# A change to a kernel

A Trainium2 kernel in raw Bass. Each change is traced through the code before it is run; then its result is given, and at the end why.

## The inputs

From the reference program:

~~~python
kernel_name = 'mk_xattn_ffn_d2_seqx_r8_d462a8'
~~~

The reference program's inputs, by name, type and shape:

~~~text
x: float32 [16, 128, 128]
ctx_1024: float32 [16, 128, 128]
L0_xattn_WQ: float32 [128, 128]
L0_xattn_WK: float32 [128, 128]
L0_xattn_WV: float32 [128, 128]
L0_xattn_WO: float32 [128, 128]
L0_xattn_bO: float32 [128]
L0_ffn_rw1: float32 [128, 128]
L0_ffn_rb1: float32 [128]
L0_ffn_rw2: float32 [128, 8]
L0_ffn_rb2: float32 [8]
L0_ffn_ew1: float32 [8, 128, 256]
L0_ffn_eb1: float32 [8, 256]
L0_ffn_ew2: float32 [8, 256, 128]
L0_ffn_eb2: float32 [8, 128]
L1_xattn_Wq: float32 [128, 128]
L1_xattn_bq: float32 [128]
L1_xattn_Wk: float32 [128, 128]
L1_xattn_bk: float32 [128]
L1_xattn_Wv: float32 [128, 128]
L1_xattn_bv: float32 [128]
L1_xattn_Wo: float32 [128, 128]
L1_xattn_bo: float32 [128]
L1_ffn_sim_matrix: float32 [128, 16]
L1_ffn_gates: float32 [16]
L1_ffn_q_proj: float32 [16, 128, 128]
L1_ffn_k_proj: float32 [16, 128, 128]
L1_ffn_v_proj: float32 [16, 128, 128]
L1_ffn_o_proj: float32 [16, 128, 128]
~~~

## The kernel

This version passes the check below. Parts that the changes do not touch are left out, as marked.

~~~python
import concourse.bass as bass
from concourse import mybir
from contextlib import ExitStack
import numpy as np
F32, F32R, BF16 = mybir.dt.float32, mybir.dt.float32r, mybir.dt.bfloat16
ALU = mybir.AluOpType
ACT = mybir.ActivationFunctionType
AX = mybir.AxisListType
B, S, D = 16, 128, 128
H, HD = 16, 8
KD = 4
QUADS, PER = 4, 4
SLOTS = 32
NEGMAX = 24
E0, H0 = 8, 256
HC = H0 // 128
E1 = 16
G, GT = 4, 4
GW = GT * S
EPS = 1e-5
TINY = 1e-24
SCALE = HD ** -0.5
SCALE1 = D ** -0.5
def r2(ap):
    return ap.bitcast(F32)
class Core:
    def __init__(self, nc, ctx):
        self.nc, self.ctx, self.phases = nc, ctx, 0
        self.bank = [ctx.enter_context(nc.psum_tensor(f"bank{i}", [128, 512], F32)) for i in range(8)]
        self.rooms, self.ew_place, self.proj_place = ExitStack(), ExitStack(), ExitStack()
        self.x = self.sb("x_res", [128, B, D])
    def sb(self, name, shape, dt=F32):
        return self.ctx.enter_context(self.nc.sbuf_tensor(name, shape, dt))
    def room(self):
        self.rooms.close()
        return lambda *what: self.at(self.rooms, *what)
    def at(self, stack, name, shape, dt=F32):
        return stack.enter_context(self.nc.sbuf_tensor(f"{name}_{self.phases}", shape, dt))
    def sem(self, name):
        one = self.nc.alloc_semaphore(name=name)
        self.sems.append(one)
        return one
    def phase(self, build, a):
        self.sems = []
        self.phases += 1
        PASSED.append(self.sem(f"passed{self.phases}"))
        build(self.nc, self, a)
        self.nc.clear_and_free_semaphores(self.sems)
        self.nc.all_engine_barrier()
def chain(eng, sem):
    count = [0]
    def link(ins):
        count[0] += 1
        ins.then_inc(sem, 1)
        eng.wait_ge(sem, count[0])
    return link
PASSED = []
def stand(eng, sem, value):
    eng.wait_ge(sem, value)
    eng.sem_inc(PASSED[-1], 1)
def setup(nc, k, a):
    sb, sem = k.sb, k.sem
# ... lines 63 to 70 left out
    k.wrows = nc.dram_tensor("wrows", (G, E1, GW), F32).ap()
# ... lines 72 to 116 left out
    k.weights_in = [nc.alloc_semaphore(name=f"weights_in{n}") for n in range(2)]
# ... lines 118 to 126 left out
        def _(sp):
            for dst, src in loads:
                sp.dma_start(dst, src).then_inc(s_load, 16)
            sp.wait_ge(s_load, 16 * len(loads))
        @block.gpsimd
        def _(pool):
            pool.memset(k.ones[:], 1.0).then_inc(s_pool, 1)
            pool.memset(k.mhalf[:], -0.5).then_inc(s_pool, 1)
            pool.wait_ge(s_pool, 2)
        @block.vector
        def _(dve):
            dve.wait_ge(s_load, 16 * len(loads))
            dve.tensor_copy(k.identr[:], k.ident[:]).then_inc(s_c, 1)
            dve.tensor_copy(k.identb[:], k.ident[:]).then_inc(s_c, 1)
            dve.tensor_copy(k.mask_qk[:], k.mask1[:].unsqueeze(1).broadcast_to([128, PER, S])).then_inc(s_c, 1)
            dve.wait_ge(s_c, 3)
ZEROED = 10
def zero_pads(pool, k, done):
    for n in range(2):
        pool.memset(r2(k.kpad[n][:]), 0.0).then_inc(done, 1)
        pool.memset(r2(k.qpad[n][:]), 0.0).then_inc(done, 1)
        pool.memset(k.vaug[n][:], 0.0).then_inc(done, 1)
    pool.wait_ge(done, 6)
    for n in range(2):
        pool.memset(r2(k.kpad[n][:, :, NEGMAX:NEGMAX + 2]), 1.0).then_inc(done, 1)
        pool.memset(k.vaug[n][:, :, HD], 1.0).then_inc(done, 1)
    pool.wait_ge(done, ZEROED)
def attention_room(k):
    sb = k.room()
# ... lines 156 to 161 left out
    k.qraw = sb("qraw", [128, 2, D])
    k.kvraw = sb("kvraw", [128, 2, 2 * D])
    k.pve = sb("pve", [128, 2, QUADS * S])
    k.rt = sb("rope_tmp", [128, 2, 2, D])
    k.kd = [sb(f"kd{n}", [128, QUADS, S], F32R) for n in range(KD)]
    k.q1 = [sb(f"q1{n}", [128, QUADS, S], F32R) for n in range(2)]
    k.q2 = [sb(f"q2{n}", [128, QUADS, S], F32R) for n in range(2)]
    k.pt = [sb(f"pt{n}", [128, PER, S]) for n in range(QUADS)]
    k.negm = sb("negm", [128, 2, H])
    k.rden = sb("rden", [128, 2, H])
def ffn_room(k, n):
    k.rooms.close()
    k.ew_place.close()
    if n:
        k.proj_place.close()
        k.p1l = [k.at(k.proj_place, f"proj_low{m}", [128, E1, 128], F32R) for m in range(3)]
    else:
        k.ew1l = k.at(k.ew_place, "ew1_low", [128, E0, H0], F32R)
        k.ew2l = k.at(k.ew_place, "ew2_low", [128, E0, HC, D], F32R)
    sb = k.room()
    k.tn, k.tT = sb("t", [128, B, D]), sb("tT", [128, B, S])
    k.stat16, k.mv16, k.rstd16 = sb("stat16", [128, B, 6]), sb("mv16", [128, B, 2]), sb("rstd16", [128, B])
    k.wT, k.wpad = (sb(s, w, F32 if n else F32R) for s, w in (("wT", [128, B * S]), ("wpad", [128, B, 128])))
    k.lg, k.ex, k.sel, k.tmp, k.best = (sb(s, [128, B, E1]) for s in ("logits", "ex", "chosen", "tmp", "best"))
    k.top, k.rn = sb("top", [128, 3, B]), sb("rn", [128, 2, B])
    depth = Z1 if n else 4
    k.hw = [sb(f"hw{m}", [128, GW]) for m in range(2)]
    k.zh, k.zl = ([sb(f"{s}{m}", [128, GW], F32R) for m in range(depth)] for s in ("z_high", "z_low"))
    if n:
        k.p1h = [sb(f"proj_high{m}", [128, E1, 128], F32R) for m in range(4)]
        k.p1l.append(sb("proj_low3", [128, E1, 128], F32R))
        k.wb = [sb(f"wb{m}", [128, GW]) for m in range(RING)]
        k.oh, k.ol = sb("o_high", [128, GW], F32R), sb("o_low", [128, GW], F32R)
        k.pT, k.vt, k.probs = (sb(s, [128, GW]) for s in ("probsT", "v_rows", "probs"))
        k.scaled = [sb(f"scaled{m}", [128, OQ, D]) for m in range(2)]
        k.side = sb("side", [128, GT, D])
        k.qkv = [sb(f"qkv{m}", [128, GW]) for m in range(3)]
        k.nm4 = sb("nm4", [128, 3, GT])
        k.wo16 = sb("w_over_den", [128, 2, GT, E1])
    else:
        k.ew1h, k.ew2h = sb("ew1_high", [128, E0, H0], F32R), sb("ew2_high", [128, E0, HC, D], F32R)
        k.th, k.tl = sb("tT_high", [128, B, S], F32R), sb("tT_low", [128, B, S], F32R)
        k.silu = sb("router_silu", [128, G, GW])
        k.hs, k.yT = [sb(f"hs{m}", [128, GW]) for m in range(2)], sb("yT", [128, GW])
def attention(nc, k, a, n):
    rope = n == 1
    attention_room(k)
    ctxT = a["ctxT"]
    IN, TK, TQ, SC, ST, PV = k.bank[0], k.bank[1], k.bank[2], k.bank[3:5], k.bank[5:7], k.bank[7]
    sem = lambda s: k.sem(f"L{n}_{s}")
    (xn_r, kv_r, kvc_r, xt_r, xtc_r, q_r, qc_r, kpad_r, ktr_r, kd_r, qpad_r, qtr_r, q1_r, vaug_r,
     s_r, max_r, slot_r, rez_r, q2tr_r, q2_r, st_r, exp_r, prob_r, pv_r, pvc_r, otr_r, on_r, ot_r, otc_r, op_r,
     res_r, var_r, rstd_r, kspin_r, khi_r, qspin_r, qhi_r, den_r, slot0_r, stat_r, bias_r, bo_r, qbias_r) = map(sem, (
        "xn", "kv", "kv_copied", "xT", "xT_copied", "q", "q_copied", "kpad", "k_turned", "kd",
        "qpad", "q_turned", "q1", "vaug", "scores", "max", "slots", "rezeroed", "q2_turned", "q2",
        "scoresT", "exp", "probs", "pv", "pv_copied", "pv_turned", "o", "oT", "oT_copied", "outproj",
        "residual", "var", "rstd", "k_spun", "k_high", "q_spun", "q_high", "den", "slot0", "stat",
        "k_bias", "x_bias", "q_bias"))
    kexp_r = [sem(f"kexp{m}") for m in range(2)]
    pads_zero = sem("pads_zero")
    kexp_zero, q2exp_zero = ([sem(f"{s}{m}_zero") for m in range(2)] for s in ("kexp", "q2exp"))
    ctx_in = [sem(f"ctx_in{m}") for m in range(2)]
    q2exp_r = [sem(f"q2exp{m}") for m in range(2)]
    if n:
        prob_r = exp_r
    def early(b, by=2):
        return isinstance(b, int) and b < by
    def steps(eng, step):
        for b in range(-1, KD):
            step(b, b % KD)
        with eng.Fori(1, B // KD - 1) as i:
            for m in range(KD):
                step(i * KD + m, m)
        for b in range(B - KD, B + 2):
            step(b, b % KD)
    def isin(b):
        return not isinstance(b, int) or 0 <= b < B
    with nc.Block() as block:
        @block.sync
        def _(sp):
            def load_ctx(b, par):
                if not early(b):
                    stand(sp, kv_r, b - 1)
                sp.dma_start(k.ctxc[:, par, :], ctxT[:, bass.ds(b * S, S)]).then_inc(ctx_in[par], 16)
            def apart(dst, src, done):
                for j in range(PER):
                    rows = slice(SLOTS * j, SLOTS * (j + 1))
                    sp.dma_start(r2(dst[rows, :, j, :]), r2(src[rows, :, :])).then_inc(done, 16)
            def step(b, m):
                par, p, pp = m % 2, b + 1, 1 - m % 2
                if n == 0 and isinstance(b, int):
                    for dst, src, done in k.load_at.get(b, ()):
                        sp.dma_start(dst, src).then_inc(done, 16)
# ... lines 255 to 273 left out
        def _(pool):
            def step(b, m):
# ... lines 276 to 278 left out
                if isin(s):
                    stand(pool, q2tr_r, s + 1)
                    pool.memset(r2(k.qpad[pp][:, :, NEGMAX:NEGMAX + 2]), 0.0).then_inc(rez_r, 1)
                if isin(b):
                    if not early(b):
# ... lines 284 to 292 left out
                if isin(p):
# ... lines 294 to 301 left out
                    split(pool, k.qpad[pp], src, (0, 1), 2, qhi_r, p, qpad_r)
                if isin(s) and n == 0:
                    for q in range(QUADS):
                        stand(pool, exp_r, QUADS * s + q + 1)
                        pool.affine_select(out=k.pt[q][:], in_=k.pt[q][:], compare_op=ALU.is_ge, fill=0.0, base=0,
                                           pattern=[[0, PER], [1, S]], channel_multiplier=-1).then_inc(prob_r, 1)
                if isinstance(b, int) and b == -1:
                    pool.memset(r2(k.q2exp[0][:]), 0.0).then_inc(q2exp_zero[0], 1)
            zero_pads(pool, k, pads_zero)
            rstd(pool, k, 0, 0, var_r, rstd_r)
            steps(pool, step)
        @block.scalar
        def _(act):
            def exps(s, quads):
                for q in quads:
                    act.wait_ge(st_r, QUADS * s + q + 1)
                    if not early(s, 1):
                        act.wait_ge(pv_r, QUADS * (s - 1) + q + 1)
                    act.activation(k.pt[q][:], ST[q % 2][:], ACT.Exp, scale=SCALE).then_inc(exp_r, 1)
            def step(b, m):
                par, p, pp, s, t = m % 2, b + 1, 1 - m % 2, b - 1, b - 2
                if isin(p):
                    act.wait_ge(kv_r, p + 1)
                    act.wait_ge(xt_r, p + 1)
                    if not early(p):
                        act.wait_ge(kpad_r, 2 * (p - 1))
                        act.wait_ge(vaug_r, p - 1)
                    act.activation(k.kvraw[:, pp, :], IN[:, 0:256], ACT.Copy).then_inc(kvc_r, 1)
                    if not early(p):
                        act.wait_ge(q_r, p - 1)
                    act.activation(k.xnT[:, pp, :], IN[:, 384:512], ACT.Copy).then_inc(xtc_r, 1)
                if isin(t):
                    act.wait_ge(pv_r, QUADS * (t + 1))
                    if not early(t):
                        act.wait_ge(otr_r, t - 1)
                    act.activation(k.pve[:, par, :], PV[:], ACT.Copy).then_inc(pvc_r, 1)
                if isin(p):
                    act.wait_ge(q_r, p + 1)
                    if not early(p):
                        act.wait_ge(qpad_r, 2 * (p - 1))
                    act.activation(k.qraw[:, pp, :], IN[:, 256:384], ACT.Copy).then_inc(qc_r, 1)
                    act.wait_ge(ktr_r, p + 1)
                    if not early(p, KD):
                        act.wait_ge(st_r, QUADS * (p - KD + 1))
                        act.wait_ge(kexp_r[pp], 32 * (p - pp))
                    act.activation(k.kd[(m + 1) % KD][:], TK[:], ACT.Copy).then_inc(kd_r, 1)
                if isin(s):
                    exps(s, (0, 1))
                if isin(t):
                    act.wait_ge(ot_r, t + 1)
                    if not early(t):
                        act.wait_ge(op_r, t - 1)
                    act.activation(k.ot[:, par, :], IN[:, 0:128], ACT.Copy).then_inc(otc_r, 1)
                if isin(s):
                    exps(s, (2, 3))
                if isin(b):
                    act.wait_ge(q2tr_r, b + 1)
                    if not early(b):
                        act.wait_ge(q2exp_r[par], 32 * (b - par))
                    act.activation(k.q2[par][:], TK[:], ACT.Copy).then_inc(q2_r, 1)
                if isin(p):
                    act.wait_ge(qtr_r, p + 1)
                    if not early(p):
                        act.wait_ge(s_r, QUADS * (p - 1))
                    act.activation(k.q1[pp][:], TQ[:], ACT.Copy).then_inc(q1_r, 1)
            steps(act, step)
        @block.vector
        def _(dve):
            def maxima(b, par, quads):
                for q in quads:
                    dve.wait_ge(s_r, QUADS * b + q + 1)
                    dve.tensor_reduce(k.negm[:, par, PER * q:PER * q + PER],
                                      SC[q % 2][:].rearrange("p (h s) -> p h s", s=S), AX.X, ALU.max,
                                      negate=True).then_inc(max_r, 1)
            def step(b, m):
# ... lines 377 to 402 left out
                if isin(b):
# ... lines 404 to 408 left out
                    dve.wait_ge(slot0_r, b + 1)
                    dve.tensor_tensor(slot[:, :, 1], k.negm[:, par, :], r2(slot[:, :, 0]), ALU.subtract)\
                       .then_inc(slot_r, 1)
                if isin(p + 1):
                    normed(dve, k, p + 1, par, k.xn[:, par, :], rstd_r, xn_r, xt_r, b + 1)
                if isin(t):
# ... lines 415 to 417 left out
                    dve.tensor_tensor(xt, IN[:, 128:256], xt, ALU.add).then_inc(res_r, 1)
                if isinstance(b, int) and b == -1:
                    dve.memset(r2(k.kexp[1][:]), 0.0).then_inc(kexp_zero[1], 1)
                if isinstance(b, int) and b == 0:
                    dve.memset(r2(k.q2exp[1][:]), 0.0).then_inc(q2exp_zero[1], 1)
            if n:
                dve.wait_ge(k.weights_in[0], 16 * k.weight_loads[0])
            moments(dve, k, 0, 0, stat_r, var_r)
            dve.memset(r2(k.kexp[0][:]), 0.0).then_inc(kexp_zero[0], 1)
            normed(dve, k, 0, 0, k.xn[:, 0, :], rstd_r, xn_r, None, 0)
            steps(dve, step)
# ... lines 429 to 432 left out
                def pass1(quads):
                    for q in quads:
                        if not early(QUADS * b + q):
                            pe.wait_ge(max_r, QUADS * b + q - 1)
                        if n == 0:
                            pe.matmul(SC[q % 2][:], k.identb[:], k.mask_qk[:], start=True, stop=False,
                                      skip_group_check=True)
                        pe.matmul(SC[q % 2][:], k.q1[par][:, q, :], k.kexp[par][:, q, :, :], start=n == 1,
                                  stop=True, skip_group_check=n == 0).then_inc(s_r, 1)
                def pass2(quads):
                    for q in quads:
                        if not early(QUADS * s + q):
                            pe.wait_ge(exp_r, QUADS * s + q - 1)
                        pe.matmul(ST[q % 2][:], k.kd[(m - 1) % KD][:, q, :], k.q2exp[pp][:, q, :, :], start=True,
                                  stop=True).then_inc(st_r, 1)
# ... lines 448 to 516 left out
def turn(pe, bank, pad, identr, done):
    for q in range(QUADS):
        mm = pe.matmul(bank[:, q * S:q * S + S], pad[:, PER * q:PER * q + PER, :], identr[:], start=True, stop=True)
    mm.then_inc(done, 1)
def split(eng, pad, src, hi, lo, first, count, done):
    s3 = src.rearrange("p (h d) -> p h d", d=HD)
    at = lambda n: pad[:, :, n * HD:n * HD + HD]
    slots = pad[:].rearrange("p h (s d) -> p h s d", d=HD)[:, :, hi[0]:hi[1] + 1:hi[1] - hi[0], :]
    eng.tensor_copy(slots, s3.unsqueeze(2).broadcast_to([128, H, 2, HD])).then_inc(first, 1)
    stand(eng, first, count + 1)
    eng.tensor_tensor(at(lo), s3, r2(at(hi[0])), ALU.subtract).then_inc(done, 2)
def spin(eng, k, src, which, sem, count):
    t1, t2 = k.rt[:, which, 0, :], k.rt[:, which, 1, :]
# ... lines 530 to 542 left out
def tile_of(t, b):
    return t[:, b, :] if isinstance(b, int) else t[:, bass.ds(b, 1), :].rearrange("p a d -> p (a d)")
def rstd(pool, k, b, par, var_r, rstd_r):
    stand(pool, var_r, b + 1)
    pool.tensor_scalar(k.rstd[:, par, :], k.mv[:, par, 1:2], EPS, None, ALU.add).then_inc(rstd_r, 1)
    pool.wait_ge(rstd_r, 2 * b + 1)
    pool.tensor_tensor(k.rstd[:, par, :], k.rstd[:, par, :], k.mhalf[:, 0:1], ALU.pow).then_inc(rstd_r, 1)
def moments(dve, k, b, par, stat_r, var_r):
    dve.bn_stats(k.stat[:, par, :], tile_of(k.x, b)).then_inc(stat_r, 1)
    stand(dve, stat_r, b + 1)
    dve.bn_aggr(k.mv[:, par, :], k.stat[:, par, :]).then_inc(var_r, 1)
def normed(dve, k, b, par, out, rstd_r, xn_r, used, used_at):
    dve.wait_ge(rstd_r, 2 * (b + 1))
    if used is not None and not (isinstance(b, int) and b < 2):
        dve.wait_ge(used, used_at)
    dve.tensor_scalar(out, tile_of(k.x, b), k.mv[:, par, 0:1], k.rstd[:, par, :],
                      ALU.subtract, ALU.mult).then_inc(xn_r, 1)
def after(eng, sem, value):
    if not (isinstance(value, int) and value <= 0):
        eng.wait_ge(sem, value)
def halves(k, n):
    return list(zip(k.p1, k.p1h, k.p1l)) if n else [(k.ew1, k.ew1h, k.ew1l), (k.ew2, k.ew2h, k.ew2l)]
def route(nc, k, n):
    ffn_room(k, n)
# ... lines 567 to 572 left out
    E = E1 if n else E0
    TR, HR, LG = k.bank[0:4], (k.bank[4], k.bank[5], k.bank[7]), k.bank[6]
# ... lines 575 to 580 left out
    with nc.Block() as block:
        @block.sync
        def _(sp):
            if n:
                for g in range(G):
                    sp.wait_ge(out_r, g + 1)
                    sp.dma_start(k.wrows[g], k.wT[0:E1, g * GW:(g + 1) * GW]).then_inc(rows_r, 16)
                sp.wait_ge(rows_r, 16 * G)
        @block.gpsimd
        def _(pool):
# ... lines 591 to 598 left out
            if n:
# ... lines 600 to 606 left out
                pool.tensor_tensor(k.sn[:], k.sim[:], k.nrm[:, 1, :], ALU.mult).then_inc(sn_r, 1)
            for i, (whole, high, low) in enumerate(weights):
                pool.wait_ge(high_r, i + 1)
                pool.tensor_tensor(low[:], whole[:], r2(high[:]), ALU.subtract).then_inc(low_r, 1)
            if n == 0:
                for g in range(G):
                    pool.wait_ge(th_r, g + 1)
                    pool.tensor_tensor(group(k.tl, g), group(k.tT, g), r2(group(k.th, g)), ALU.subtract).then_inc(tl_r, 1)
        @block.vector
        def _(dve):
# ... lines 617 to 619 left out
            def stats(g):
                for b in range(g * GT, (g + 1) * GT):
                    dve.bn_stats(k.stat16[:, b, :], k.x[:, b, :]).then_inc(stat_r, 1)
                for b in range(g * GT, (g + 1) * GT):
                    dve.wait_ge(stat_r, b + 1)
                    dve.bn_aggr(k.mv16[:, b, :], k.stat16[:, b, :]).then_inc(mv_r, 1)
            def norm(g):
                dve.wait_ge(mv_r, GT * (g + 1))
                dve.wait_ge(rstd_r, g + 1)
                for b in range(g * GT, (g + 1) * GT):
                    dve.tensor_scalar(k.tn[:, b, :], k.x[:, b, :], k.mv16[:, b, 0:1], k.rstd16[:, b:b + 1],
                                      ALU.subtract, ALU.mult).then_inc(t_r, 1)
            stats(0)
            for g in range(1, G):
                stats(g)
                norm(g - 1)
            norm(G - 1)
            dve.memset(k.wpad[:] if n else r2(k.wpad[:]), 0.0).then_inc(pad_r, 1)
            if n == 0:
                rows = lambda first: k.ident[:, first:first + E].unsqueeze(2).broadcast_to([128, E, 128])
# ... lines 640 to 652 left out
            if n:
                dve.wait_ge(rn_r, 1)
                link(dve.tensor_tensor(lg, raw, wide(k.rn[:, 0, :]), ALU.mult))
                link(dve.tensor_tensor(lg, lg, k.sig[:].unsqueeze(1).broadcast_to([128, B, E]), ALU.subtract))
            else:
                link(dve.tensor_tensor(lg, raw, k.rb2[:].unsqueeze(1).broadcast_to([128, B, E]), ALU.add))
# ... lines 659 to 673 left out
            if n:
# ... lines 675 to 680 left out
                top = k.rn[:, 1, :]
            dve.tensor_tensor(ex, lg, wide(top), ALU.subtract).then_inc(for_exp, 1)
            dve.wait_ge(exped, 1)
            link(dve.tensor_tensor(ex, ex, sel, ALU.mult))
# ... lines 685 to 690 left out
            else:
                link(dve.tensor_copy(k.wpad[:, :, 0:E], ex))
                dve.tensor_tensor(k.wpad[:, :, E:2 * E], ex, r2(k.wpad[:, :, 0:E]), ALU.subtract).then_inc(wpad_r, 1)
        @block.scalar
        def _(act):
            act.wait_ge(k.weights_in[n], 16 * k.weight_loads[n])
            for whole, high, _ in weights:
                act.activation(high[:], whole[:], ACT.Copy).then_inc(high_r, 1)
            if n:
                act.wait_ge(sq_r, 1)
                act.activation(k.sig[:], k.gates[:], ACT.Exp, scale=-1.0).then_inc(gate_r, 1)
            for g in range(G):
                act.wait_ge(tt_r, GT * (g + 1))
                act.activation(flat(group(k.tT, g)), TR[g][:], ACT.Copy).then_inc(ttc_r, 1)
            if n == 0:
                for g in range(G):
                    act.wait_ge(hr_r, g + 1)
                    act.activation(k.silu[:, g, :], HR[g % 3][:], ACT.Silu, bias=k.rb1[:]).then_inc(hrc_r, 1)
                for g in range(G):
                    act.activation(flat(group(k.th, g)), TR[g][:], ACT.Copy).then_inc(th_r, 1)
            act.wait_ge(for_exp, 1)
            act.activation(ex, ex, ACT.Exp).then_inc(exped, 1)
            for g in range(G):
                act.wait_ge(turned, g + 1)
                act.activation(k.wT[:, g * GW:(g + 1) * GW], TR[g][:], ACT.Copy).then_inc(out_r, 1)
        @block.tensor
        def _(pe):
            def logits(g):
                for t in range(GT):
                    b = g * GT + t
                    rows = k.silu[:, g, t * S:(t + 1) * S] if n == 0 else k.tT[:, b, :]
                    pe.wait_ge(hrc_r if n == 0 else ttc_r, g + 1)
                    if n:
                        pe.wait_ge(sn_r, 1)
                    pe.matmul(LG[:, b * E:(b + 1) * E], rows, k.sn[:] if n else k.rw2[:], start=True, stop=True)\
                      .then_inc(lg_r, 1)
            if n:
                pe.wait_ge(sq_r, 1)
                pe.matmul(LG[:, 0:E1], k.ones[:], k.sq[:], start=True, stop=True).then_inc(n2_r, 1)
            for g in range(G):
                for t in range(GT):
                    b = g * GT + t
                    pe.wait_ge(t_r, b + 1)
                    pe.transpose(TR[g][:, t * S:t * S + S], k.tn[:, b, :], k.ident[:]).then_inc(tt_r, 1)
            for g in range(G + 1):
                if n == 0 and g < G:
                    pe.wait_ge(ttc_r, g + 1)
                    after(pe, hrc_r, g - 2)
                    pe.matmul(HR[g % 3][:], k.rw1[:], flat(group(k.tT, g)), start=True, stop=True).then_inc(hr_r, 1)
                if g > 1:
                    logits(g - 2)
            logits(G - 1)
            pe.wait_ge(wpad_r, 1)
            if n == 0:
                pe.wait_ge(th_r, G)
            for g in range(G):
                for t in range(GT):
                    at = TR[g][:, t * S:t * S + S]
                    if n:
                        mm = pe.transpose(at, k.wpad[:, g * GT + t, :], k.ident[:])
                    else:
                        mm = pe.matmul(at, k.wpad[:, g * GT + t, :], k.identr[:], start=True, stop=True)
                mm.then_inc(turned, 1)
RING, Z1, AHEAD, OQ = 8, 6, 3, 4
ATTEND_AT = (1, 4, 8)
UNITS_AT = {e: ((1, e - 9),) for e in range(9, E1)} | {E1: ((1, 7), (1, 8))} | {e: ((2, e + 9),) for e in range(0, 7)}
LATE = tuple(UNITS_AT[e][0] for e in range(0, 7))
UNITS = GT * E1 // OQ
BY_ACT = (1, 3, 5, 9, 11, 13)
BY_DVE = tuple(u for u in range(UNITS) if u not in BY_ACT)
def three(pe, out, w, x, first, last):
    (wh, wl), (xh, xl) = w, x
    pe.matmul(out, wh, xh, start=first, stop=False)
    pe.matmul(out, wl, xh, start=False, stop=False)
    return pe.matmul(out, wh, xl, start=False, stop=last)
def experts0(nc, k):
    sem = lambda s: k.sem(f"X0_{s}")
    WB, U, Y, T = k.bank[0:2], k.bank[2:4], k.bank[4], k.bank[5]
    wb_r, u_r, silu_r, hw_r, high_r, low_r, down_r, y_r, yc_r, yt_r, res_r = map(sem, (
        "wB", "up", "silu", "weighted", "high", "low", "down", "y", "y_copied", "yT", "residual"))
    N = E0 * HC
    LAG, Z = 4, 4
    def groups(eng, body):
        body(0)
        with eng.Fori(1, G) as g:
            body(g)
        body(G)
    with nc.Block() as block:
        def low(eng, v):
            eng.tensor_tensor(k.zl[v % Z][:], k.hw[v % 2][:], r2(k.zh[v % Z][:]), ALU.subtract).then_inc(low_r, 1)
        @block.gpsimd
        def _(pool):
            with pool.Fori(0, G) as g:
                for v in range(N):
                    u = g * N + v
                    pool.wait_ge(high_r, u + 1)
                    low(pool, v)
        @block.vector
        def _(dve):
            def body(g):
                for v in range(N):
                    u = g * N + v
                    if v == LAG + 4 and not (isinstance(g, int) and g == 0):
                        dve.wait_ge(yt_r, g)
                        xg = k.x[:, bass.ds((g - 1) * GT, GT), :]
                        dve.tensor_tensor(xg, T[:].rearrange("p (t d) -> p t d", d=D), xg, ALU.add).then_inc(res_r, 1)
                    if isinstance(g, int) and g == G:
                        continue
                    e, c = v // HC, v % HC
                    if c == 0:
                        after(dve, wb_r, g * E0 + e + 1)
                    after(dve, silu_r, u + 1)
                    after(dve, low_r, u - 1)
                    dve.tensor_tensor(k.hw[c][:], k.hs[c][:], WB[e % 2][:], ALU.mult).then_inc(hw_r, 1)
            groups(dve, body)
        @block.scalar
        def _(act):
            def body(g):
                def high(u, v):
                    if isinstance(g, int) and u < 0:
                        return
                    act.wait_ge(hw_r, u + 1)
                    after(act, down_r, u + 1 - Z)
                    act.activation(k.zh[v % Z][:], k.hw[v % 2][:], ACT.Copy).then_inc(high_r, 1)
                for v in range(N):
                    u = g * N + v
                    if v == LAG and not (isinstance(g, int) and g == 0):
                        act.wait_ge(y_r, g)
                        act.activation(k.yT[:], Y[:], ACT.Copy).then_inc(yc_r, 1)
                    if not (isinstance(g, int) and g == G):
                        e, c = v // HC, v % HC
                        after(act, u_r, u + 1)
                        after(act, hw_r, u - 1)
                        act.activation(k.hs[c][:], U[c][:], ACT.Silu, bias=k.eb1[:, e, c:c + 1]).then_inc(silu_r, 1)
                    if not (isinstance(g, int) and g == G and v):
                        high(u - 1, (v - 1) % N)
            groups(act, body)
        @block.tensor
        def _(pe):
            def body(g):
                first, end = isinstance(g, int) and g == 0, isinstance(g, int) and g == G
                def down(v, u):
                    e, c = v // HC, v % HC
                    if v == 0:
                        if not first:
                            stand(pe, yc_r, g)
                        pe.matmul(Y[:], k.eb2[0:2 * E0, :], r2(k.wT[0:2 * E0, bass.ds(g * GW, GW)]), start=True, stop=False)
                    pe.wait_ge(low_r, u + 1)
                    three(pe, Y[:], (k.ew2h[:, e, c, :], k.ew2l[:, e, c, :]), (k.zh[v % Z][:], k.zl[v % Z][:]),
                          False, v == N - 1).then_inc(down_r, 1)
                for v in range(N):
                    u = g * N + v
                    e, c = v // HC, v % HC
                    if not end:
                        if c == 0:
                            after(pe, hw_r, u - 2)
                            pe.matmul(WB[e % 2][:], k.sel0[:, e, :], k.wT[:, bass.ds(g * GW, GW)], start=True,
                                      stop=True).then_inc(wb_r, 1)
                        after(pe, silu_r, u - 1)
                        at = slice(c * 128, (c + 1) * 128)
                        three(pe, U[c][:], (k.ew1h[:, e, at], k.ew1l[:, e, at]),
                              (k.th[:, bass.ds(g * GT, GT), :], k.tl[:, bass.ds(g * GT, GT), :]), True, True)\
                            .then_inc(u_r, 1)
                    if v < LAG and not first:
                        down(N - LAG + v, u - LAG)
                        if v == LAG - 1:
                            pe.wait_ge(down_r, g * N)
                            pe.sem_inc(y_r, 1)
                    if v >= LAG and not end:
                        down(v - LAG, u - LAG)
                    if v == LAG + 2 and not first:
                        pe.wait_ge(yc_r, g)
                        after(pe, res_r, g - 1)
                        for t in range(GT):
                            mm = pe.transpose(T[:, t * S:t * S + S], k.yT[:, t * S:t * S + S], k.ident[:])
                        mm.then_inc(yt_r, 1)
            groups(pe, body)
def experts1(nc, k, a):
    sem = lambda s: k.sem(f"X1_{s}")
    QKV, OUT, A, M = k.bank[0:3], k.bank[3:5] + k.bank[7:8], k.bank[5], k.bank[6]
    wb_r = [sem(f"wB{m}") for m in range(RING)]
    (z_r, high_r, low_r, used_r, qc_r, kc_r, vc_r, s_r, max_r, exp_r, den_r, wo_r, pt_r, ptc_r, vn_r, vnc_r, o_r,
     oh_r, ol_r, y_r, yd_r, chain_r, ya_r, side_r, sidechain_r, put_r, sent_r) = map(sem, (
        "weighted", "high", "low", "used", "q_copied", "k_copied", "v_copied", "scores", "max", "exp", "den",
        "w_over_den", "probsT", "probsT_copied", "v_turned", "v_rows", "o", "o_high", "o_low", "out", "out_by_dve",
        "out_chain", "out_by_act", "side", "side_chain", "put", "sent"))
    N, Z = E1, Z1
    tile = lambda x, t: x[:, t * S:t * S + S]
    split3 = lambda x: x.rearrange("p (t s) -> p t s", s=S)
    def units_of(mine, g, u):
        return len(mine) * g + sum(m < u for m in mine)
    def units_done(eng, n):
        g, u = divmod(n, UNITS)
        if u in BY_DVE:
            eng.wait_ge(yd_r, units_of(BY_DVE, g, u) + 1)
        else:
            eng.wait_ge(ya_r, units_of(BY_ACT, g, u) + 1)
    def steps(weigh, attend, unit, evacuate):
        for v in range(AHEAD):
            weigh(v)
        for g in range(G + 1):
            for e in range(N + 1):
                if g < G and e < N and g * N + e + AHEAD < G * N:
                    weigh(g * N + e + AHEAD)
                if g < G and e == N:
                    evacuate(g)
                if g and e in ATTEND_AT:
                    attend(g - 1, ATTEND_AT.index(e))
                for lag, u in UNITS_AT.get(e, ()):
                    if g >= lag:
                        unit(g - lag, u)
        for _, u in LATE:
            unit(G - 1, u)
    with nc.Block() as block:
        @block.sync
        def _(sp):
            def send(g):
                sp.wait_ge(put_r, GT * (g + 1))
                sp.dma_start(a["out"][:, g * GT:(g + 1) * GT, :], k.x[:, g * GT:(g + 1) * GT, :]).then_inc(sent_r, 16)
            for v in range(G * N):
                g, e = divmod(v, N)
                if v >= RING:
                    sp.wait_ge(z_r, v - RING + 1)
                sp.dma_start(k.wb[v % RING][:], k.wrows[g, e].partition_broadcast(128)).then_inc(wb_r[v % RING], 16)
                if e == N - 1 and g > 1:
                    send(g - 2)
            send(G - 2)
            send(G - 1)
            sp.wait_ge(sent_r, 16 * G)
        @block.gpsimd
        def _(pool):
            chained = [0]
            def weigh(v):
                pool.wait_ge(high_r, v + 1)
                after(pool, used_r, v + 1 - Z)
                pool.tensor_tensor(k.zl[v % Z][:], k.hw[v % 2][:], r2(k.zh[v % Z][:]), ALU.subtract).then_inc(low_r, 1)
            def unit(g, u):
                if u not in BY_ACT:
                    return
                t, q = divmod(u, GT)
                n = units_of(BY_ACT, g, u)
                fresh = all(m // GT != t for m in BY_ACT if m < u)
                pool.wait_ge(ya_r, n + 1)
                part = k.scaled[n % 2]
                side = k.side[:, t, :]
                if fresh:
                    after(pool, put_r, GT * (g - 1) + t + 1)
                for c in range(1 if fresh else 0, OQ):
                    after(pool, sidechain_r, chained[0])
                    before = part[:, 0, :] if fresh and c == 1 else side
                    pool.tensor_tensor(side, before, part[:, c, :], ALU.add).then_inc(sidechain_r, 1)
                    chained[0] += 1
                pool.wait_ge(sidechain_r, chained[0])
                pool.sem_inc(side_r, 1)
            def nothing(*_):
                return None
            steps(weigh, nothing, unit, nothing)
        @block.vector
        def _(dve):
            chained = [0]
            def weigh(v):
                g, e = divmod(v, N)
                dve.wait_ge(wb_r[v % RING], 16 * (v // RING + 1))
                after(dve, low_r, v - 1)
                src = k.tT[:, g * GT:(g + 1) * GT, :].rearrange("p t s -> p (t s)")
                dve.tensor_tensor(k.hw[v % 2][:], src, k.wb[v % RING][:], ALU.mult).then_inc(z_r, 1)
            def evacuate(g):
                dve.wait_ge(used_r, N * (g + 1))
                after(dve, s_r, g)
                dve.tensor_copy(k.qkv[1][:], QKV[1][:]).then_inc(kc_r, 1)
            def attend(g, stage):
                if stage == 0:
                    dve.wait_ge(s_r, g + 1)
                    dve.tensor_reduce(k.nm4[:, 0, :], split3(A[:]), AX.X, ALU.max, negate=True).then_inc(max_r, 1)
                if stage == 1:
                    dve.wait_ge(exp_r, GT * (g + 1))
                    dve.reciprocal(k.nm4[:, 2, :], k.nm4[:, 1, :]).then_inc(den_r, 1)
                    dve.wait_ge(den_r, g + 1)
                    after(dve, put_r, GT * (g - 1))
                    dve.tensor_tensor(k.wo16[:, g % 2], k.ex[:, g * GT:(g + 1) * GT, :],
                                      k.nm4[:, 2, :].unsqueeze(2).broadcast_to([128, GT, E1]), ALU.mult).then_inc(wo_r, 1)
                if stage == 2:
                    dve.wait_ge(oh_r, g + 1)
                    after(dve, y_r, UNITS * g)
                    dve.tensor_tensor(k.ol[:], A[:], r2(k.oh[:]), ALU.subtract).then_inc(ol_r, 1)
            def unit(g, u):
                t, q = divmod(u, GT)
                xt = k.x[:, g * GT + t, :]
                if u in BY_DVE:
                    dve.wait_ge(y_r, UNITS * g + u + 1)
                    dve.wait_ge(wo_r, g + 1)
                    for c in range(OQ):
                        after(dve, chain_r, chained[0])
                        e = OQ * q + c
                        dve.scalar_tensor_tensor(xt, tile(OUT[(UNITS * g + u) % 3], c), k.wo16[:, g % 2, t, e:e + 1], xt, ALU.mult, ALU.add)\
                           .then_inc(chain_r, 1)
                        chained[0] += 1
                    dve.wait_ge(chain_r, chained[0])
                    dve.sem_inc(yd_r, 1)
                if q == GT - 1:
                    dve.wait_ge(side_r, units_of(BY_ACT, g, u + 1))
                    dve.wait_ge(chain_r, chained[0])
                    dve.tensor_tensor(xt, xt, k.side[:, t, :], ALU.add).then_inc(put_r, 1)
            steps(weigh, attend, unit, evacuate)
        @block.scalar
        def _(act):
            def weigh(v):
                act.wait_ge(z_r, v + 1)
                after(act, used_r, v + 1 - Z)
                act.activation(k.zh[v % Z][:], k.hw[v % 2][:], ACT.Copy).then_inc(high_r, 1)
            def evacuate(g):
                act.wait_ge(used_r, N * (g + 1))
                after(act, s_r, g)
                act.activation(k.qkv[0][:], QKV[0][:], ACT.Copy, scale=SCALE1).then_inc(qc_r, 1)
                after(act, vn_r, g)
                act.activation(k.qkv[2][:], QKV[2][:], ACT.Copy).then_inc(vc_r, 1)
            def attend(g, stage):
                if stage == 0:
                    act.wait_ge(vn_r, g + 1)
                    after(act, o_r, g)
                    act.activation(k.vt[:], M[:], ACT.Copy).then_inc(vnc_r, 1)
                    act.wait_ge(max_r, g + 1)
                    for t in range(GT):
                        act.activation(tile(k.probs, t), tile(A, t), ACT.Exp, bias=k.nm4[:, 0, t:t + 1],
                                       accum_out=k.nm4[:, 1, t:t + 1]).then_inc(exp_r, 1)
                if stage == 1:
                    act.wait_ge(pt_r, g + 1)
                    act.activation(k.pT[:], M[:], ACT.Copy).then_inc(ptc_r, 1)
                if stage == 2:
                    act.wait_ge(o_r, g + 1)
                    after(act, y_r, UNITS * g)
                    act.activation(k.oh[:], A[:], ACT.Copy).then_inc(oh_r, 1)
            def unit(g, u):
                if u not in BY_ACT:
                    return
                t, q = divmod(u, GT)
                n = units_of(BY_ACT, g, u)
                act.wait_ge(y_r, UNITS * g + u + 1)
                act.wait_ge(wo_r, g + 1)
                after(act, side_r, n - 1)
                for c in range(OQ):
                    e = OQ * q + c
                    mm = act.activation(k.scaled[n % 2][:, c, :], tile(OUT[(UNITS * g + u) % 3], c), ACT.Identity,
                                        scale=k.wo16[:, g % 2, t, e:e + 1])
                mm.then_inc(ya_r, 1)
            steps(weigh, attend, unit, evacuate)
        @block.tensor
        def _(pe):
            def attend(g, stage):
                if stage == 0:
                    pe.wait_ge(qc_r, g + 1)
                    pe.wait_ge(kc_r, g + 1)
                    after(pe, ol_r, g)
                    for t in range(GT):
                        mm = pe.matmul(tile(A, t), tile(k.qkv[0], t), tile(k.qkv[1], t), start=True, stop=True)
                    mm.then_inc(s_r, 1)
                    pe.wait_ge(vc_r, g + 1)
                    after(pe, ptc_r, g)
                    for t in range(GT):
                        mm = pe.transpose(tile(M, t), tile(k.qkv[2], t), k.ident[:])
                    mm.then_inc(vn_r, 1)
                if stage == 1:
                    pe.wait_ge(exp_r, GT * (g + 1))
                    pe.wait_ge(vnc_r, g + 1)
                    for t in range(GT):
                        mm = pe.transpose(tile(M, t), tile(k.probs, t), k.ident[:])
                    mm.then_inc(pt_r, 1)
                if stage == 2:
                    pe.wait_ge(ptc_r, g + 1)
                    for t in range(GT):
                        mm = pe.matmul(tile(A, t), tile(k.vt, t), tile(k.pT, t), start=True, stop=True)
                    mm.then_inc(o_r, 1)
            def unit(g, u):
                t, q = divmod(u, GT)
                n = UNITS * g + u
                pe.wait_ge(ol_r, g + 1)
                if n >= 3:
                    units_done(pe, n - 3)
                four = slice(OQ * q, OQ * q + OQ)
                three_by(pe, OUT[(UNITS * g + u) % 3][:], (tile(k.oh, t), tile(k.ol, t)), (k.p1h[3][:, four, :], k.p1l[3][:, four, :]))\
                    .then_inc(y_r, 1)
            def qkv(v):
                g, e = divmod(v, N)
                if e == 0:
                    after(pe, qc_r, g)
                    after(pe, kc_r, g)
                    after(pe, vc_r, g)
                pe.wait_ge(low_r, v + 1)
                for bank, high, low in zip(QKV, k.p1h, k.p1l):
                    mm = three(pe, bank[:], (high[:, e, :], low[:, e, :]), (k.zh[v % Z][:], k.zl[v % Z][:]),
                               e == 0, e == N - 1)
                mm.then_inc(used_r, 1)
            for g in range(G + 1):
                for e in range(N + 1):
                    if g < G and e < N:
                        qkv(g * N + e)
                    if g and e in ATTEND_AT:
                        attend(g - 1, ATTEND_AT.index(e))
                    for lag, u in UNITS_AT.get(e, ()):
                        if g >= lag:
                            unit(g - lag, u)
            for _, u in LATE:
                unit(G - 1, u)
def three_by(pe, out, x, w):
    (xh, xl), (wh, wl) = x, w
    pe.matmul(out, xh, wh, start=True, stop=False)
    pe.matmul(out, xh, wl, start=False, stop=False)
    return pe.matmul(out, xl, wh, start=False, stop=True)
def program(nc, a):
    with ExitStack() as ctx:
        k = Core(nc, ctx)
        k.phase(setup, a)
        k.phase(lambda nc, k, a: attention(nc, k, a, 0), a)
        k.phase(lambda nc, k, a: route(nc, k, 0), a)
        k.phase(lambda nc, k, a: experts0(nc, k), a)
        k.phase(lambda nc, k, a: attention(nc, k, a, 1), a)
        k.phase(lambda nc, k, a: route(nc, k, 1), a)
        k.phase(experts1, a)
        for place in (k.rooms, k.ew_place, k.proj_place):
            place.close()
def host(inputs):
    f = lambda x: np.ascontiguousarray(np.asarray(x))
    i = {n: np.asarray(v) for n, v in inputs.items()}
    o = {"x": i["x"].transpose(1, 0, 2), "ctxT": i["ctx_1024"].transpose(2, 0, 1).reshape(D, B * S)}
    for n, (q, kk, v, w, bo) in enumerate((("L0_xattn_WQ", "L0_xattn_WK", "L0_xattn_WV", "L0_xattn_WO", "L0_xattn_bO"),
                                    ("L1_xattn_Wq", "L1_xattn_Wk", "L1_xattn_Wv", "L1_xattn_Wo", "L1_xattn_bo"))):
        o |= {f"wqT{n}": i[q].T, f"wkT{n}": i[kk].T, f"wvT{n}": i[v].T, f"woT{n}": i[w].T, f"bo{n}": i[bo].reshape(D)}
    o |= {"bq": i["L1_xattn_bq"].reshape(D), "bk": i["L1_xattn_bk"].reshape(D), "bv": i["L1_xattn_bv"].reshape(D)}
    for n in ("rw1", "rb1", "rw2", "ew1", "eb1", "ew2", "eb2"):
        o[n] = i["L0_ffn_" + n]
    o["rb1"] = o["rb1"].reshape(D, 1)
    o["rb2"] = i["L0_ffn_rb2"].reshape(E0)
    o["ew1"] = o["ew1"].transpose(1, 0, 2)
    o["eb1"] = o["eb1"].reshape(E0, HC, 128).transpose(2, 0, 1)
    o["ew2"] = o["ew2"].reshape(E0, HC, 128, D).transpose(2, 0, 1, 3)
    o["sim"], o["gates"] = i["L1_ffn_sim_matrix"], i["L1_ffn_gates"]
    for n, p in enumerate("qkvo"):
        o[f"proj{n}"] = i[f"L1_ffn_{p}_proj"].transpose(1, 0, 2)
    o["c_ident"] = np.eye(128, dtype=np.float32)
    o["c_iota"] = np.tile(E1 - np.arange(E1, dtype=np.float32), (128, 1))
# ... lines 1131 to 1136 left out
def kernel(**inputs):
    import concourse.bacc as bacc
    from concourse.bass_utils import run_bass_kernel_spmd
    nc = bacc.Bacc("TRN2", target_bir_lowering=False, num_devices=1)
    arrays = host(inputs)
    a = {n: nc.dram_tensor(f"in_{n}", v.shape, mybir.dt.from_np(v.dtype), kind="ExternalInput").ap()
         for n, v in arrays.items()}
    a["out"] = nc.dram_tensor("out_y", (S, B, D), F32, kind="ExternalOutput").ap()
    program(nc, a)
    r = run_bass_kernel_spmd(nc, [{f"in_{n}": v for n, v in arrays.items()}], core_ids=[0])
    return r.results[0]["out_y"].transpose(1, 0, 2)
~~~

## The check

Each version is built for the chip and then run in the instruction-level simulator with its race detector on. The run must end, and the outputs must be finite and agree with the reference within bounds. A version can fail by a data race, a semaphore race, a deadlock, NaN or inf, wrong values, a read of memory that it has not written, or a refusal by the build. The simulator fills memory that was never written with NaN and refuses most reads of bytes that still belong to an earlier tile.

## Change 1, to the kernel above

~~~diff
--- before.py
+++ after.py
@@ -754,7 +754,7 @@
 RING, Z1, AHEAD, OQ = 8, 6, 3, 4
 ATTEND_AT = (1, 4, 8)
 UNITS_AT = {e: ((1, e - 9),) for e in range(9, E1)} | {E1: ((1, 7), (1, 8))} | {e: ((2, e + 9),) for e in range(0, 7)}
-LATE = tuple(UNITS_AT[e][0] for e in range(0, 7))
+LEFT = ((9,), (10, 11), (12, 13, 14, 15))
 UNITS = GT * E1 // OQ
 BY_ACT = (1, 3, 5, 9, 11, 13)
 BY_DVE = tuple(u for u in range(UNITS) if u not in BY_ACT)
@@ -888,18 +888,22 @@
     def steps(weigh, attend, unit, evacuate):
         for v in range(AHEAD):
             weigh(v)
-        for g in range(G + 1):
+        for g in range(G):
             for e in range(N + 1):
-                if g < G and e < N and g * N + e + AHEAD < G * N:
+                if e < N and g * N + e + AHEAD < G * N:
                     weigh(g * N + e + AHEAD)
-                if g < G and e == N:
+                if e == N:
                     evacuate(g)
                 if g and e in ATTEND_AT:
                     attend(g - 1, ATTEND_AT.index(e))
                 for lag, u in UNITS_AT.get(e, ()):
                     if g >= lag:
                         unit(g - lag, u)
-        for _, u in LATE:
+        for stage, left in enumerate(LEFT):
+            attend(G - 1, stage)
+            for u in left:
+                unit(G - 2, u)
+        for u in range(UNITS):
             unit(G - 1, u)
     with nc.Block() as block:
         @block.sync
@@ -1080,16 +1084,20 @@
                     mm = three(pe, bank[:], (high[:, e, :], low[:, e, :]), (k.zh[v % Z][:], k.zl[v % Z][:]),
                                e == 0, e == N - 1)
                 mm.then_inc(used_r, 1)
-            for g in range(G + 1):
+            for g in range(G):
                 for e in range(N + 1):
-                    if g < G and e < N:
+                    if e < N:
                         qkv(g * N + e)
                     if g and e in ATTEND_AT:
                         attend(g - 1, ATTEND_AT.index(e))
                     for lag, u in UNITS_AT.get(e, ()):
                         if g >= lag:
                             unit(g - lag, u)
-            for _, u in LATE:
+            for stage, left in enumerate(LEFT):
+                attend(G - 1, stage)
+                for u in left:
+                    unit(G - 2, u)
+            for u in range(UNITS):
                 unit(G - 1, u)
 def three_by(pe, out, x, w):
     (xh, xl), (wh, wl) = x, w
~~~

### Trace

1. The diff, hunk by hunk.
 - Hunk 1 replaces `LATE` by `LEFT = ((9,), (10, 11), (12, 13, 14, 15))`, a table of unit indices per attention stage.
 - Hunk 2 changes `steps` in `experts1`, used by pool, vector and scalar. The outer loop ends at g = 3, and a tail follows: `attend(G - 1, stage)`, then `unit(G - 2, u)` for that stage's left units, then all 16 `unit(G - 1, u)`.
 - Hunk 3 makes the same change in the tensor queue's own loop.
 - Touched through these: banks A, M and OUT; `k.oh`, `k.ol`, `k.wo16`, `k.scaled`, `k.side`; semaphores `y_r`, `yd_r`, `ya_r`, `oh_r`, `ol_r`, `o_r`, `put_r`. No shape or allocation changes.

2. Constants and coverage. `UNITS = GT * E1 // OQ` = 4*16/4 = 16. Does every unit still run exactly once, in rising order? In the loop at g = 3, e 0..6 gives unit(1, 9..15), e 9..15 gives unit(2, 0..6) and e 16 gives unit(2, 7) and unit(2, 8). The tail then gives unit(2, 9), unit(2, 10..11), unit(2, 12..15) and unit(3, 0..15). Each appears once and in order, so counts such as `UNITS * g + u + 1` still name the right unit. `LATE` has no remaining use in the printed lines.

3. Dropped conditions. `weigh` keeps its bound `g * N + e + AHEAD < G * N`: the last call is at g = 3, e = 12, v = 63. `evacuate` runs at e = 16 for g 0..3, and `qkv` covers v 0..63. The removed `g < G` tests were always true in the shortened loop. That closes.

4. Tail order. The old g = 4 pass ran attend(3,0) at e = 1, attend(3,1) at e = 4, units (2, 9..15) at e 0..6, and attend(3,2) only at e = 8. The new tail places attend(3,2) before unit(2, 12..15) on every queue that uses it. Stages 0 and 1 also move slightly relative to units 9..13.

5. Stage 0. Tensor waits `qc_r` 4, `kc_r` 4 and `ol_r` 3. Scalar and vector increment the first two in evacuate(3), and vector incremented `ol_r` to 3 in attend(2,2) at g = 3, e = 8. Scalar waits `vn_r` 4, `o_r` 3 and `max_r` 4, while vector waits `s_r` 4. None needs a unit from the tail. Tensor's unit(2,9), n = 41, then needs unit 38, which is (2,6), already ahead of the tail on vector. It can proceed.

6. Stage 1. Vector waits `exp_r` 16, then `after(dve, put_r, GT * (g - 1))` = 8, reached by unit(1,15) in pass g = 3. That protects `wo16[:, 1]`, whose previous readers are the g = 1 units. Is every scalar read of that half finished too? `put_r` for each tile follows `side_r`, which pool raises after consuming scalar's `ya_r`, so 8 covers them. Tensor's unit(2,10), n = 42, needs 39 = (2,7); unit(2,11), n = 43, needs 40 = (2,8). Both are ahead on vector.

7. Stage 2 on tensor. It waits `ptc_r` 4, which scalar increments in attend(3,1), writes A, and raises `o_r` to 4. Scalar's exps of A finished before: tensor waited `exp_r` 16 in stage 1. So A has no reader left, and tensor passes on to unit(2,12).

8. Stage 2 on scalar: `act.wait_ge(o_r, g + 1)` = 4, then `after(act, y_r, UNITS * g)` = 48. The latter guards `k.oh` against the g = 2 units still reading it. Who brings `y_r` to 48? Each tensor unit adds one, so the 48th increment is n = 47, unit(2,15). Can tensor reach it while scalar stands here? The waits per unit are followed next.

9. Tensor, unit(2,12..15). `pe.wait_ge(ol_r, 3)` is met.
 - n = 44: `units_done(pe, 41)` is (2,9), in `BY_ACT`: `ya_r` >= 6*2+3+1 = 16. Scalar issued unit(2,9) before attend(3,1). Met.
 - n = 45: 42 is (2,10), in `BY_DVE`. Vector issued it after attend(3,1), before attend(3,2). Met.
 - n = 46: 43 is (2,11), in `BY_ACT`: `ya_r` >= 17. Scalar issued it before attend(3,2); its `side_r` wait of 15 comes from pool's unit(2,5) and later pool work is not needed. Met, so `y_r` reaches 47.
 - n = 47: 44 is (2,12). Index 12 is not in (1, 3, 5, 9, 11, 13), so it is vector's. `BY_DVE` has 0, 2, 4, 6, 7, 8, 10 below it, seven entries, so the wait is `yd_r` >= 10*2+7+1 = 28.

10. Vector. `yd_r` becomes 28 only at the end of its unit(2,12), which `steps` puts after attend(3,2). That stage begins `dve.wait_ge(oh_r, g + 1)` = 4. The fourth `oh_r` increment is attached to scalar's `k.oh` copy in attend(3,2), behind the `y_r` >= 48 wait of step 8.

11. The ring closes: tensor at unit(2,15) waits for `yd_r` 28; vector at attend(3,2) waits for `oh_r` 4; scalar at attend(3,2) waits for `y_r` 48; that increment belongs to tensor's unit(2,15). Could another source supply any count? `y_r` is incremented only in tensor's `unit`, `yd_r` only in vector's, `oh_r` only in scalar's stage 2. Each wait stands in its queue ahead of the instruction the next one needs. The Trainium skill states that scalar and vector queues are strict FIFO and that tensor matmuls keep program order (the PSUM and TensorE pages), so nothing slips past.

12. Check against the passing order. There, unit(2,12..15) preceded attend(3,2) on vector, and in passes 2 and 3 units (lag 2, 9..15) end at e = 6 while stage 2 is at e = 8. `y_r` 48 was reachable then. The difference is exactly the move in the last `LEFT` group.

13. Remaining places. Pool has `nothing` for attend; it reaches unit(2,13), which waits `ya_r` 18 from scalar's unit(2,13), behind the stuck stage 2. Sync's `send(G - 2)` waits `put_r` 12, needing unit(2,15) on vector. Both starve as a consequence. Is there a race before the stop? The `OUT` ring still goes through `units_done(n - 3)`, `k.scaled` through `side_r`, and A and M through the waits in steps 5 to 7. No new unordered access appears before the stop.

14. Weighing. The cycle among tensor, vector and scalar holds on every schedule, since it rests on fixed queue orders and exact counts (`y_r` stays at 47). No earlier fault was found. The forecast is a hang in `experts1`, in the tail's third stage.

Verdict before the run: it deadlocks (chance of passing: 2 in 100).

### Result

The version deadlocked.

~~~text
DeadlockException: Deadlock detected!
simulate(): machine quiescent with 12 timeline(s) still parked — deadlock:
  Core 0: DVE waits for ACT, ACT waits for PE, PE waits for DVE.
  The program has branches, so an instruction said to be still to come may never run.
  Core 0: DVE is stuck at I-8742 (EventSemaphore, just before kernel.py:979): X1_o_high (Sem128) is 3 and must be >= 4. ACT I-9287 (Activation, kernel.py:1026) would add 1, but ACT is stuck at it.
  Core 0: ACT is stuck at I-9287 (Activation, kernel.py:1026): X1_out (Sem130) is 47 and must be >= 48. PE I-10318 (Matmult, kernel.py:1106) would add 1, but comes 2 instructions after I-10316, where PE is stuck; 16 more instructions would add to it.
  Core 0: PE is stuck at I-10316 (Matmult, kernel.py:1104): X1_out_by_dve (Sem131) is 27 and must be >= 28. DVE I-8755 (EventSemaphore, just before kernel.py:989) would add 1, but comes 7 instructions after I-8742, where DVE is stuck; 12 more instructions would add to it.
  Core 0: SP is stuck at I-7713 (DMACopy, kernel.py:913): X1_put (Sem136) is 11 and must be >= 12. DVE I-8782 (TensorTensor, kernel.py:997) would add 1, but comes 21 instructions after I-8742, where DVE is stu
~~~

## Trying a fix

Steps 8 to 11 found this fault: DVE needs X1_o_high 4, ACT needs X1_out 48, and PE needs X1_out_by_dve 28. The last group of `LEFT` sets it off. A repair must place unit(2, 12..15) before attend(3, 2) in both shared tail loops; the table alone does that. SP only starves; its line is cut.

~~~diff
--- before.py
+++ after.py
@@ -755,5 +755,5 @@
 ATTEND_AT = (1, 4, 8)
 UNITS_AT = {e: ((1, e - 9),) for e in range(9, E1)} | {E1: ((1, 7), (1, 8))} | {e: ((2, e + 9),) for e in range(0, 7)}
-LEFT = ((9,), (10, 11), (12, 13, 14, 15))
+LEFT = ((9,), (10, 11, 12, 13, 14, 15), ())
 UNITS = GT * E1 // OQ
 BY_ACT = (1, 3, 5, 9, 11, 13)
~~~

Vector now reaches unit(2, 12) before its `oh_r` wait, so `yd_r` reaches 28, tensor issues unit(2, 15), and `y_r` reaches 48 before stage 2. All 16 units of each group remain in rising order. Scalar and pool exchange `ya_r` 18 and `side_r` 18 without stage 2. Units of g = 2 use `wo16[:, 0]`, while stage 1 writes the other half. No space changes; the main risk is an unnoticed fault in the final 16 units, which the hang hid. Chance of passing: 95 in 100.

The patched version passed the check.

The run confirms that the ring is gone and that the last 16 units, hidden by the hang, pass too; the patched version was not run on a chip. The patch cures the fault with no new wait. It gives up the change's placing of attend(3, 2) ahead of unit(2, 12..15), while the shortened loops and the tail stay. The "must" above is too strict: with the buffers and waits as they are, only DVE's unit(2, 12) has to stand before its stage 2, since the increment that PE lacks at unit(2, 15) comes from it. The printed waits show that units (2, 13..15) could stay behind the stage; that smaller move was not run.

## Why change 1 failed

A wait that guards reuse of a buffer can be met only if the work that brings its count does not itself wait for anything behind that wait. Here `k.oh` is single, and its last group 2 reader depends on DVE's earlier units. Before the change, units (2, 9..15) ended at e = 6 and stage 2 stood at e = 8, which protected these lines. The Trainium skill's PSUM and TensorE pages supply the queue rule: strict FIFO on ACT and DVE, matmuls in program order. A chip would therefore hang too (not run).

The trace in hindsight. The forecast of the hang was right, by the true cause. Steps 8 to 11 decided it and hold, and step 9's counts for the units that pass agree with the code. The result bears out step 13's claim that sync starves as a consequence. The passing run of the patched version, which moves only units (2, 12..15), bears out step 12: the fault lay in the last `LEFT` group, and by step 10 it was the place of unit(2, 12) that closed the ring. The last sentence of step 4 goes one unit too far: unit(2, 13) came after stages 0 and 1 before the change and still does, so only units 9 to 12 change place against them. Nothing rested on that. It also supports steps 2 and 3, since the reshaped loops pass. No deciding step rested on left-out lines.

To carry over. When a stage is moved ahead of work units in several in-order queues, take each buffer-reuse wait in that stage, find the unit that supplies its last count, and follow that unit's own waits through the other queues for one that now stands behind the moved stage.
